# A change to a kernel

A Trainium2 kernel in raw Bass. Each change is traced through the code before it is run; then its result is given, and at the end why.

## The inputs

From the reference program:

~~~python
kernel_name = 'mk_decoder_preln_d1_seqx_r4_34b5cd'
~~~

The reference program's inputs, by name, type and shape:

~~~text
x: float32 [8, 512, 256]
ctx_768: float32 [8, 512, 192]
L0_attn_Wq: float32 [256, 512]
L0_attn_Wk: float32 [256, 512]
L0_attn_Wv: float32 [256, 512]
L0_attn_Wo: float32 [512, 256]
L0_xattn_Wq: float32 [256, 256]
L0_xattn_bq: float32 [256]
L0_xattn_Wk: float32 [192, 256]
L0_xattn_bk: float32 [256]
L0_xattn_Wv: float32 [192, 256]
L0_xattn_bv: float32 [256]
L0_xattn_Wo: float32 [256, 256]
L0_xattn_bo: float32 [256]
L0_ffn_Wr: float32 [256, 8]
L0_ffn_br: float32 [8]
L0_ffn_W_up: float32 [4, 256, 682]
L0_ffn_b_up: float32 [4, 682]
L0_ffn_W_down: float32 [8, 682, 256]
L0_ffn_b_down: float32 [8, 256]
~~~

## The kernel

This version passes the check below. Parts that the changes do not touch are left out, as marked.

~~~python
from contextlib import ExitStack
import concourse.bass as bass
from concourse import mybir
F32, BF16, F16 = mybir.dt.float32, mybir.dt.bfloat16, mybir.dt.float16
U32, I32 = mybir.dt.uint32, mybir.dt.int32
ALU = mybir.AluOpType
ACT = mybir.ActivationFunctionType
AX = mybir.AxisListType
P = 128
SHIFT_UNIT = 64.0
MASKED = -1.0e30
LN_EPS = 1e-5
RSQRT_BITS = float(0x5F3759DF)
NEWTON_STEPS = 3
NEWTON_OPS = 4 * NEWTON_STEPS
# ... lines 16 to 21 stand in the diff
    dve.tensor_scalar(v, var, LN_EPS, None, ALU.add).then_inc(semaphore, 1)
    dve.wait_ge(semaphore, before + 1)
    dve.tensor_scalar(y.bitcast(U32), v.bitcast(U32), 1, None, ALU.logical_shift_right).then_inc(semaphore, 1)
    dve.tensor_scalar(neg_half, v, -0.5, None, ALU.mult).then_inc(semaphore, 1)
    dve.wait_ge(semaphore, before + 3)
    dve.tensor_scalar(y.bitcast(I32), y.bitcast(I32), -1.0, RSQRT_BITS, ALU.mult, ALU.add).then_inc(semaphore, 1)
def newton(pool, y, neg_half, one_half, t, semaphore, before):
    n = before
    for _ in range(NEWTON_STEPS):
        for out, in0, in1, op in ((t, y, y, ALU.mult), (t, t, neg_half, ALU.mult), (t, t, one_half, ALU.add),
                                  (y, y, t, ALU.mult)):
            pool.tensor_tensor(out, in0, in1, op).then_inc(semaphore, 1)
            n = n + 1
            pool.wait_ge(semaphore, n)
# ... lines 36 to 44 stand in the diff
        for b in range(batches):
# ... lines 46 to 55 stand in the diff
    def prologue(self):
# ... lines 57 to 75 stand in the diff
            out += [("tr", i) for i in range(4 if self.cross else 2)]
        return out
    def at(self, section, *key):
        if isinstance(section, (str, int)):
            return self.table[(section,) + key]
        bank, one = self.table[(1,) + key]
        again, two = self.table[(2,) + key]
        assert bank == again
        return bank, section * (two - one) + (2 * one - two)
def attention(nc, stack, name, cross, x, src, weights, consts):
    B, NT, C = x.shape[1], x.shape[2], x.shape[3]
    last_batch = B - 1
    CD = 16 if cross else 32
    CK = src.shape[-1]
    KT = [(0, P), (1, CK - P)]
    NV = 16 * CD
    SCALE = 0.25
    WID = [512] * 4 if cross else [512, 384, 256, 128]
    Q0 = [512 - w for w in WID]
# ... lines 95 to 101 stand in the diff
    PER_UNIT = 16 * RESTACKS
    PROJECTED = projected_after(cross)
    WEIGHTS = 4 * TILES + (16 if cross else 3)
    ident, mask_qk, mask_kq, ident_b = consts["ident"], consts["mask_qk"], consts["mask_kq"], consts["ident_b"]
    def sb(n, shape, dt=F32):
        return stack.enter_context(nc.sbuf_tensor(f"{name}_{n}", shape, dt))
    def ps(n, shape):
        return stack.enter_context(nc.psum_tensor(f"{name}_{n}", shape, F32))
    def sem(n):
        return stack.enter_context(nc.semaphore(f"{name}_{n}"))
    wq = sb("wq", [P, 2, 16 * CD])
    wk = sb("wk", [P, 2, 16 * CD])
    wv = sb("wv", [P, 2, NV])
    wo = sb("wo", [P, 4, C])
# ... lines 116 to 122 left out
    qh, ql, kh, kl = (sb(n, [P, TILES, 512], F16) for n in ("qh", "ql", "kh", "kl"))
    qs = sb("qs", [P, 4, 4, 512], F16)
    ks = sb("ks", [P, 4, 4, 512], F16)
    rowmax = sb("rowmax", [P, 2, 16])
    shift_h = sb("shift_h", [16, 2, P], F16)
# ... lines 128 to 150 stand in the diff
    ln_stats, ln_aggr, ln_rstd, xn_ready = sem("ln_stats"), sem("ln_aggr"), sem("ln_rstd"), sem("xn_ready")
    hi_ready = sem("hi_ready")
    restacked = {w: [sem(f"{w}_restacked{g}") for g in range(4)] for w in "qk"}
# ... lines 154 to 161 stand in the diff
    def turns(b, g):
        return 2 * b + g // 2
    def wait(eng, semaphore, value):
        if not isinstance(value, int) or value > 0:
            eng.wait_ge(semaphore, value)
    def fill(eng, use):
        bank, n = use
        wait(eng, free[bank], n)
        return work[bank]
    def filled(eng, use):
        bank, n = use
        eng.wait_ge(full[bank], n + 1)
        return work[bank]
    def freed(eng, use):
        eng.wait_ge(free[use[0]], use[1] + 1)
    N_TR = 4 if cross else 2
    def last_transposes(b, section):
        if isinstance(b, int) and b == 0:
            return [banks.at("pro", "tr", i) for i in range(N_TR)]
# ... lines 181 to 186 stand in the diff
            to = dst[SPLIT * s:SPLIT * s + SPLIT, g, :, :]
            for r in range(32 // CD):
                row = 32 * g + CD * r
                eng.dma_start(to if CD == 32 else to.rearrange("p (t r) n -> p r t n", t=2)[:, r],
                              part[row:row + CD, :, :]).then_inc(restacked[what][g], 16)
    def steps(eng, emit, prologue, epilogue):
        prologue()
        for g in range(4):
            emit(0, g, True, False)
        with eng.Fori(1, last_batch) as b:
            for g in range(4):
                emit(b, g, False, False)
        for g in range(4):
            emit(last_batch, g, False, True)
        epilogue()
    block = stack.enter_context(nc.Block())
    @block.sync
    def _(sp):
        if not cross:
            sp.dma_start(x[:, 0, :, :], src[0].rearrange("(t p) c -> p t c", p=P)).then_inc(first_loaded, 16)
        for w_sb, w, tiles in ((wq, weights["Wq"], [(0, P), (1, P)]), (wk, weights["Wk"], KT)):
            for t, rows in tiles:
                columns = w[t * P:t * P + rows, :].rearrange("p (g m k) -> p m g k", g=4, k=32)
                for m in range(TILES):
                    sp.dma_start(w_sb[0:rows, t, m * P:(m + 1) * P].rearrange("p (g k) -> p g k", g=4), columns[:, m])\
                      .then_inc(weights_loaded, 16)
# ... lines 213 to 219 stand in the diff
            for b_sb, w in ((bq, weights["bq"]), (bk, weights["bk"])):
                for g in range(4):
                    sp.dma_start(b_sb[32 * g:32 * g + 32, :], w[64 * g:64 * g + 64].rearrange("(t k) -> k t", t=2),
                                 allow_slow_non_contiguous=True).then_inc(weights_loaded, 16)
            sp.dma_start(bv[:, :], weights["bv"].rearrange("(a n) -> a n", a=1).to_broadcast([P, NV])).then_inc(weights_loaded, 16)
            sp.dma_start(bo[:, :], weights["bo"].rearrange("(a n) -> a n", a=1).to_broadcast([P, C])).then_inc(weights_loaded, 16)
        else:
            sp.dma_start(wo[:, :, :], weights["Wo"].rearrange("(g p) n -> p g n", p=P)).then_inc(weights_loaded, 16)
        def load_context(b):
            if not (isinstance(b, int) and b == 0):
                transposed(sp, b - 1)
            sp.dma_start(ctx_in[:, :, 0:CK], src[b].rearrange("(t p) c -> p t c", p=P)).then_inc(src_loaded, 16)
        def place_shift(b, g, section, key):
            freed(sp, banks.at(section, *key, "mt"))
            for r, part in enumerate((shift_h, shift_l)):
                sp.dma_start(qs[SHIFT_ROW + r:SHIFT_ROW + r + 1, g, :, :].rearrange("p j (i c) -> p (j i) c", c=P),
                             part[:, g % 2, :]).then_inc(shift_placed[g % 2], 16)
# ... lines 237 to 268 stand in the diff
            for b in range(1, B):
                wait(pool, src_loaded, 16 * (b - 1))
                pool.dma_start(x[:, b, :, :], src[b].rearrange("(t p) c -> p t c", p=P)).then_inc(src_loaded, 16)
        pool.memset(qs[:, :, :, :], 0.0).then_inc(consts_set, 1)
        pool.memset(ks[:, :, :, :], 0.0).then_inc(consts_set, 1)
        pool.wait_ge(consts_set, 2)
        pool.memset(ks[SHIFT_ROW:SHIFT_ROW + 2, :, :, :], SHIFT_UNIT).then_inc(consts_set, 1)
# ... lines 276 to 281 stand in the diff
            pool.memset(val[:, :, :, CD:], 1.0).then_inc(consts_set, 1)
            pool.wait_ge(weights_loaded, 16 * WEIGHTS)
        def deviations(b):
# ... lines 285 to 291 left out
        def prologue():
            deviations(0)
        def emit(b, g, first, last):
# ... lines 295 to 298 left out
    def _(pe):
        def transposes(b, section, g):
            pe.wait_ge(xn_ready, 4 * b + 4)
            for c in range(2):
                use = banks.at(section, *g, "tr", c)
                dst = fill(pe, use)
                for i in range(NT):
                    ins = pe.transpose(dst[:, i * P:(i + 1) * P], xn[:, i, c * P:(c + 1) * P], ident[:, :])
                ins.then_inc(full[use[0]], 1)
            if cross:
                pe.wait_ge(src_loaded, 16 * b + 16)
                for c, rows in KT:
                    use = banks.at(section, *g, "tr", 2 + c)
                    dst = fill(pe, use)
                    for i in range(NT):
                        ins = pe.transpose(dst[:, i * P:(i + 1) * P], ctx_in[:, i, c * P:(c + 1) * P], ident[:, :])
                    ins.then_inc(full[use[0]], 1)
        def project(b, tile, section, key):
            if tile == 0:
                for use in last_transposes(b, section)[-2:]:
                    freed(pe, use)
            for what, w in (("q", wq), ("k", wk)):
                use = banks.at(section, *key, what, tile)
                dst = fill(pe, use)
                tiles = KT if what == "k" else [(0, P), (1, P)]
                act = kvT if what == "k" else xnT
                for t, rows in tiles:
# ... lines 326 to 337 stand in the diff
                                start=True, stop=cross)
                if not cross:
                    ins = pe.matmul(dst[:, i * P:w], ident_b[:, :], mask_qk[:, :], start=False, stop=True)
# ... lines 341 to 348 stand in the diff
                pe.wait_ge(shift_placed[g % 2], SHIFT_DMA * turns(b, g) + SHIFT_DMA)
            wait(pe, exp_done, 8 * unit(b, g) + 2 * j + half - 1)
            for kb in (2 * half, 2 * half + 1):
                at = OFF[kb] - 1024 * half
                dst = score[half][:, at:at + WID[kb]]
                ins = pe.matmul(dst, ks[0:STACK, g, j, kb * P:(kb + 1) * P], qs[0:STACK, g, j, Q0[kb]:512],
                                start=True, stop=cross)
                if not cross:
                    ins = pe.matmul(score[half][:, at:at + P], ident_b[:, :], mask_kq[:, :], start=False, stop=True)
            ins.then_inc(scores_ready, 1)
        def weigh(b, g, kb, section=None):
# ... lines 360 to 366 stand in the diff
            cols = slice(Q0[kb], 512)
            for j in range(4):
                lhs = val[:, kb, 4 * g + j, :] if cross else val[:, kb, (4 * g + j) * CD:(4 * g + j + 1) * CD]
                ins = pe.matmul(out_ps[32 * j:32 * j + 32, cols], lhs, probs[:, g % 2, j, OFF[kb]:OFF[kb] + WID[kb]],
                                start=kb == 0, stop=kb == 3, tile_position=(0, 32 * j))
            if kb == 3 and cross:
                ins.then_inc(pv_done, 1)
        def add_up(b, g, kb):
            for j in range(4):
                ins = pe.matmul(sum_ps[32 * j:32 * j + 32, Q0[kb]:512], consts["ones"][:, 0:32],
                                probs[:, g % 2, j, OFF[kb]:OFF[kb] + WID[kb]],
# ... lines 378 to 388 stand in the diff
                dst = fill(pe, use)
                tiles = (2 * n, 2 * n + 1) if cross else (n,)
                for m, i in enumerate(tiles):
                    for t, rows in KT:
# ... lines 393 to 400 stand in the diff
                for m in range(2):
                    i = 2 * n + m
                    for g in range(4):
                        ins = pe.matmul(dst[:, m * C:(m + 1) * C], attT[:, g, i * P:(i + 1) * P], wo[:, g, :],
                                        start=g == 0, stop=g == 3)
# ... lines 406 to 426 stand in the diff
                if begun:
                    weigh(*ahead(b, g, -1), j, b)
# ... lines 429 to 442 stand in the diff
                transposes(b + 1, b, (g,))
        def epilogue():
            for kb in range(4):
# ... lines 446 to 454 stand in the diff
        def high_parts(b, tile, section, key):
            if tile == 0 and not (isinstance(b, int) and b == 0):
                for r in restacked.values():
                    act.wait_ge(r[3], PER_UNIT * b)
            for what, dst in (("q", qh), ("k", kh)):
                use = banks.at(section, *key, what, tile)
                ps_ = filled(act, use)
                if cross:
                    bias = (bq if what == "q" else bk)[:, tile:tile + 1]
# ... lines 464 to 486 stand in the diff
            for n in range(V_USES):
                use = banks.at(section, g, "v", n)
                ps_ = filled(act, use)
                act.activation(val[:, n, :], ps_[:, :], ACT.Copy).then_inc(free[use[0]], 1)
        def keep_transposed(b, section, g):
            for c in range(4 if cross else 2):
                use = banks.at(section, *g, "tr", c)
                ps_ = filled(act, use)
                dst, rows = (xnT, P) if c < 2 else (ctxT, KT[c - 2][1])
                act.activation(dst[0:rows, c % 2, :], ps_[0:rows, :], ACT.Copy).then_inc(free[use[0]], 1)
        def prologue():
            if cross:
                act.wait_ge(weights_loaded, 16 * WEIGHTS)
            keep_transposed(0, "pro", ())
            for t in range(TILES):
# ... lines 502 to 522 stand in the diff
        def statistics(b):
            if not cross:
                if isinstance(b, int) and b == 0:
# ... lines 526 to 536 left out
        def layer_norm(b):
            dve.wait_ge(ln_rstd, NEWTON_OPS * b + NEWTON_OPS)
            if not (isinstance(b, int) and b == 0):
                transposed(dve, b - 1)
            for i in range(NT):
                dve.tensor_scalar(xn[:, i, :], x[:, b, i, :], meanvar[:, i, 0:1], rstd[:, i:i + 1],
                                  ALU.subtract, ALU.mult).then_inc(xn_ready, 1)
        def low_parts(b, tile, section, key):
            for m, (what, hi, lo) in enumerate((("q", qh, ql), ("k", kh, kl))):
                use = banks.at(section, *key, what, tile)
                dve.wait_ge(hi_ready, 2 * (TILES * b + tile) + m + 1)
                if cross:
                    bias = (bq if what == "q" else bk)[:, tile:tile + 1]
                    ins = dve.scalar_tensor_tensor(out=lo[:, tile, :], in0=work[use[0]][:, :], scalar=bias,
                                                   in1=hi[:, tile, :], op0=ALU.add, op1=ALU.subtract)
# ... lines 552 to 560 stand in the diff
                ins.then_inc(free[use[0]], 1)
        def shift_low(b, g, section, key):
            use = banks.at(section, *key, "mt")
# ... lines 564 to 580 stand in the diff
                use = banks.at(section, g, "v", n)
                ps_ = filled(dve, use)
                for m in range(2):
                    ins = dve.tensor_tensor(val[:, 2 * n + m, :, 0:CD],
                                            ps_[:, m * NV:(m + 1) * NV].rearrange("p (h d) -> p h d", h=16),
                                            bv[:, :].rearrange("p (h d) -> p h d", h=16), ALU.add)
                ins.then_inc(free[use[0]], 1)
        def residual(b, section, key):
            if cross:
                dve.wait_ge(bo_added, b + 1)
            for n in range(2):
                use = banks.at(section, *key, "wo", n)
                ps_ = filled(dve, use)
                xs = x[:, b, 2 * n:2 * n + 2, :].rearrange("p t c -> p (t c)")
                dve.tensor_tensor(xs, xs, ps_[:, :], ALU.add).then_inc(free[use[0]], 1)
        def prologue():
# ... lines 597 to 599 left out
            layer_norm(0)
            for t in range(TILES):
                low_parts(0, t, "pro", ())
# ... lines 603 to 629 stand in the diff
    B, NT, C = x.shape[1], x.shape[2], x.shape[3]
    T = B * NT
    E = a["L0_ffn_W_down"].shape[0]
# ... lines 633 to 636 left out
    Q = CAP // P
# ... lines 638 to 641 left out
    HI, LO = CAP // 32, 32
    BITS = 30
    outer = stack
    rows = nc.dram_tensor("token_rows", [T * P, ROW], F32).ap()
    def sb(n, shape, dt=F32, s=None):
        return (s or outer).enter_context(nc.sbuf_tensor("ffn_" + n, shape, dt))
    def sem(n):
        return outer.enter_context(nc.semaphore("ffn_" + n))
# ... lines 650 to 653 left out
    ident = sb("ident", [P, P])
    mid = sb("mid", [P, FT, CAP])
    down_cleared, up_loaded, down_loaded = sem("down_cleared"), sem("up_loaded"), sem("down_loaded")
    DOWN_DMAS = 3 * E
    UP_DMAS = 2 + GROUPS
    x_stored, rows_stored, gates_stored = sem("x_stored"), sem("rows_stored"), sem("gates_stored")
    with ExitStack() as s:
# ... lines 661 to 670 left out
        ones_b, before = sb2("ones_b", [P, P], BF16), sb2("before", [P, P], BF16)
# ... lines 672 to 677 left out
        count, need = sb2("count", [P, E]), sb2("need", [P, E])
# ... lines 679 to 692 left out
        consts_made, const_steps, router_loaded = sem("consts_made"), sem("const_steps"), sem("router_loaded")
        ln_stats, ln_aggr, ln_guess, ln_rstd, xn_ready = (sem(n) for n in ("ln_stats", "ln_aggr", "ln_guess", "ln_rstd", "xn_ready"))
        turned, turned_kept, logits_done, logits_kept = (sem(n) for n in ("turned", "turned_kept", "logits_done", "logits_kept"))
        chain, shifted, exps_done, gates_ready = (sem(n) for n in ("chain", "shifted", "exps_done", "gates_ready"))
        over_ready, over_counted, search, mask_ready, mask_counted = (
            sem(n) for n in ("over_ready", "over_counted", "search", "mask_ready", "mask_counted"))
        picks_ready, picked, folded_ready, idx_turned, idx_ready = (
            sem(n) for n in ("picks_ready", "picked", "folded_ready", "idx_turned", "idx_ready"))
        with nc.Block() as block:
            @block.sync
            def _(sp):
# ... lines 704 to 729 left out
                sp.wait_ge(x_stored, 16 * B)
                sp.wait_ge(rows_stored, 16 * B)
                sp.wait_ge(gates_stored, 16)
            @block.gpsimd
            def _(pool):
# ... lines 735 to 742 left out
                step(pool.affine_select(out=ident[:, :], in_=ident[:, :], compare_op=ALU.not_equal, fill=1.0, base=0,
                                        pattern=[[-1, P]], channel_multiplier=1))
                step(pool.memset(ones_b[:, :], 1.0))
                step(pool.memset(before[:, :], 1.0))
                step(pool.affine_select(out=before[:, :], in_=before[:, :], compare_op=ALU.is_gt, fill=0.0, base=0,
                                        pattern=[[1, P]], channel_multiplier=-1))
                step(pool.memset(diag[:, :, :], 1.0))
                step(pool.affine_select(out=diag[:, :, :], in_=diag[:, :, :], compare_op=ALU.is_ge, fill=0.0, base=0,
                                        pattern=[[-HI, E], [0, LO]], channel_multiplier=1))
                step(pool.affine_select(out=diag[:, :, :], in_=diag[:, :, :], compare_op=ALU.is_ge, fill=0.0, base=HI - 1,
                                        pattern=[[HI, E], [0, LO]], channel_multiplier=-1))
# ... lines 754 to 768 left out
            def _(dve):
# ... lines 770 to 783 left out
                with dve.Fori(0, B) as b:
                    for i in range(NT):
                        dve.tensor_scalar(xn[:, b, i, :], x[:, b, i, :], meanvar[:, 4 * b + i, 0:1],
                                          rstd[:, bass.ds(4 * b + i, 1)], ALU.subtract, ALU.mult).then_inc(xn_ready, 1)
# ... lines 788 to 792 left out
                dve.wait_ge(logits_kept, B)
                step(dve.tensor_reduce(red[:, :], logits[:, :, :], AX.X, ALU.max))
                dve.tensor_tensor(logits[:, :, :], logits[:, :, :], red[:, :].unsqueeze(2).broadcast_to([P, T, E]),
                                  ALU.subtract).then_inc(shifted, 1)
# ... lines 797 to 799 left out
                dve.tensor_tensor(gates[:, :, :], logits[:, :, :], red[:, :].unsqueeze(2).broadcast_to([P, T, E]),
                                  ALU.mult).then_inc(gates_ready, 1)
# ... lines 802 to 806 left out
                with dve.Fori(0, BITS) as k:
# ... lines 808 to 817 left out
                    dve.scalar_tensor_tensor(out=trial[:, :], in0=count[:, :], scalar=float(CAP), in1=trial[:, :],
                                             op0=ALU.is_ge, op1=ALU.mult).then_inc(search, 1)
# ... lines 820 to 839 left out
                dve.tensor_scalar(over[:, :, :], sel[:, :, :], 1.0, None, ALU.mult).then_inc(mask_ready, 1)
# ... lines 841 to 849 left out
                dve.wait_ge(rows_stored, 16 * B)
# ... lines 851 to 868 left out
            def _(act):
                with act.Fori(0, B) as b:
                    for c in range(2):
                        act.wait_ge(turned, 2 * b + c + 1)
                        act.activation(xT[:, c, :], turn_ps[c][:, :], ACT.Copy).then_inc(turned_kept, 1)
                act.wait_ge(shifted, 1)
                act.activation(logits[:, :, :], logits[:, :, :], ACT.Exp).then_inc(exps_done, 1)
            @block.tensor
            def _(pe):
# ... lines 878 to 917 left out
                pe.transpose(idxT_ps[0:LO, 0:P], folded[:, :], ident[:, :]).then_inc(idx_turned, 1)
    taken = [sb(f"taken{i}", [P, Q, ROW]) for i in range(2)]
    takenT = sb("takenT", [P, 2, CAP])
    made = [sb(f"made{i}", [P, Q, C]) for i in range(2)]
# ... lines 922 to 924 left out
    gathered = [sem(f"gathered{i}") for i in range(2)]
    added, turned2, turned2_kept, up_done, silu_done, down_done, made_ready = (
        sem("e_" + n) for n in ("added", "turned", "turned_kept", "up_done", "silu_done", "down_done", "made_ready"))
    out_rows = out.rearrange("b n c -> (b n) c")
    with nc.Block() as block:
        @block.gpsimd
        def _(pool):
# ... lines 932 to 940 left out
            for e in range(E):
# ... lines 942 to 945 left out
                for q in range(Q):
                    pool.wait_ge(made_ready, Q * e + q + 1)
                    pool.indirect_dma_start(
                        out=out_rows, out_offset=bass.IndirectOffsetOnAxis(ap=idx[:, e * Q + q:e * Q + q + 1], axis=0),
                        in_=made[e % 2][:, q, :], in_offset=None, compute_op=ALU.add).then_inc(added, 16)
            pool.wait_ge(added, 16 * Q * E)
        @block.tensor
        def _(pe):
            def turn(e):
# ... lines 955 to 1000 left out
        def _(dve):
# ... lines 1002 to 1007 left out
            for e in range(E):
# ... lines 1009 to 1012 left out
                for q in range(Q):
                    n = Q * e + q
                    dve.wait_ge(down_done, n + 1)
                    dve.tensor_scalar(made[e % 2][:, q, :], down_ps[n % 2][:, 0:C], taken[e % 2][:, q, C + e:C + e + 1],
                                      None, ALU.mult).then_inc(made_ready, 1)
# ... lines 1018 to 1024 stand in the diff
    with nc.Block() as block:
        @block.gpsimd
        def _(pool):
            for n, v in (("ident", 0.0), ("spread", 0.0), ("ident_b", 0.0), ("mask_qk", 0.0), ("mask_kq", 0.0),
                         ("ones", 1.0)):
                pool.memset(c[n][:, :], v).then_inc(cleared, 1)
            pool.wait_ge(cleared, 6)
            for n in ("ident", "ident_b"):
# ... lines 1033 to 1045 stand in the diff
    with ExitStack() as whole:
        x = whole.enter_context(nc.sbuf_tensor("x_sb", [P, B, N // P, C], F32))
        with ExitStack() as s:
            consts = make_consts(nc, s)
            with ExitStack() as phase:
                attention(nc, phase, "self", False, x, a["x"], {n: a["L0_attn_" + n] for n in ("Wq", "Wk", "Wv", "Wo")}, consts)
            if until >= 2:
                with ExitStack() as phase:
                    attention(nc, phase, "cross", True, x, a["ctx_768"],
                          {n: a["L0_xattn_" + n] for n in ("Wq", "Wk", "Wv", "Wo", "bq", "bk", "bv", "bo")}, consts)
        if until < 3:
            st = whole.enter_context(nc.semaphore("st"))
            with nc.Block() as block:
                @block.sync
                def _(sp):
                    for b in range(B):
                        sp.dma_start(out[b].rearrange("(t p) c -> p t c", p=P), x[:, b, :, :]).then_inc(st, 16)
                    sp.wait_ge(st, 16 * B)
# ... lines 1064 to 1085 left out
~~~

## The check

Each version is built for the chip and then run in the instruction-level simulator with its race detector on. The run must end, and the outputs must be finite and agree with the reference within bounds. A version can fail by a data race, a semaphore race, a deadlock, NaN or inf, wrong values, a read of memory that it has not written, or a refusal by the build. The simulator fills memory that was never written with NaN and refuses most reads of bytes that still belong to an earlier tile.

## Change 1, to the kernel above

~~~diff
--- before.py
+++ after.py
@@ -16,6 +16,7 @@
 SHIFT_ROW = 96
 STACK = 98
 SHIFT_DMA = 2 * 16
+RINV_SCALE = 1024.0
 def ahead(b, g, d):
     return b + (g + d) // 4, (g + d) % 4
 def guess(dve, y, v, neg_half, var, semaphore, before):
@@ -36,9 +37,9 @@
 def projected_after(cross):
     return [1, 3] if cross else [0, 1, 2, 3]
 class WorkBanks:
-    def __init__(self, cross, batches):
+    def __init__(self, cross, batches, banks):
         self.cross, self.batches = cross, batches
-        self.table, self.count = {}, [0, 0]
+        self.table, self.count = {}, [0] * banks
         self.turn = 0
         for key in self.prologue():
             self._add(("pro",) + key)
@@ -46,10 +47,10 @@
             for g in range(4):
                 for key in self.step(b, g):
                     self._add((b, g) + key)
-        for key in (("wo", 0), ("wo", 1)):
+        for key in (("sp", 0), ("sp", 1), ("wo", 0), ("wo", 1)):
             self._add(("epi",) + key)
     def _add(self, key):
-        bank = self.turn % 2
+        bank = self.turn % len(self.count)
         self.turn += 1
         self.table[key] = (bank, self.count[bank])
         self.count[bank] += 1
@@ -57,19 +58,27 @@
         out = [("tr", i) for i in range(4 if self.cross else 2)]
         for n in range(2 if self.cross else 4):
             out += [("q", n), ("k", n)]
-        return out + [("mx", j, i) for j in range(4) for i in range(4)] + [("mt",)]
+        return out + [("mx", j, i) for j in range(4) for i in range(4)] + [("mt",)] + [("mx", 4, i) for i in range(4)]
     def step(self, b, g):
         last = b == self.batches - 1
         out = []
         for j in range(4):
-            if not (last and g == 3):
-                out += [("mx", j, i) for i in range(4)]
-            if j == 0 and g == 1 and b >= 1:
+            head = (j + 1) % 4
+            if j < 3 and not (last and g == 3):
+                out += [("mx", head, i) for i in range(4)]
+            if j == 3:
+                if not (last and g >= 2):
+                    out += [("mx", 0, 0)]
+                if not (last and g == 3):
+                    out += [("mt",)]
+                if not (last and g >= 2):
+                    out += [("mx", 0, i) for i in range(1, 4)]
+            if j == 0 and g == 2 and b >= 1:
                 out += [("wo", 0), ("wo", 1)]
             if g == 1 and not last and j in projected_after(self.cross):
                 out += [("q", projected_after(self.cross).index(j)), ("k", projected_after(self.cross).index(j))]
-        if not (last and g == 3):
-            out += [("mt",)]
+        if b >= 1 or g >= 2:
+            out += [("sp",)]
         if g == 0:
             out += [("v", i) for i in range(2 if self.cross else 4)]
         if g == 0 and not last:
@@ -95,7 +104,8 @@
     OFF = [0, 512, 1024, 1536] if cross else [0, 512, 1024, 1280]
     EXP = [1024, 1024] if cross else [896, 384]
     SPLIT = CD
-    banks = WorkBanks(cross, B)
+    WORK = 3 if cross else 2
+    banks = WorkBanks(cross, B, WORK)
     V_USES = 2 if cross else 4
     TILES = 16 * CD // P
     RESTACKS = 3 * (2 if cross else 1)
@@ -128,23 +138,27 @@
     shift_l = sb("shift_l", [16, 2, P], F16)
     probs = sb("probs", [P, 2, 4, 2048])
     attT = sb("attT", [P, 4, 512])
-    rinv = sb("rinv", [P, 512])
+    raw = sb("raw", [P, 512])
+    sums_c, rinv_c = sb("sums_c", [P, 16]), sb("rinv_c", [P, 16])
+    rinv_cs = sb("rinv_cs", [P, 2, 16], F16)
+    rinv_rows = sb("rinv_rows", [P, 512], F16)
     if cross:
         ctx_in = sb("ctx_in", [P, NT, 2 * P])
         ctxT = sb("ctxT", [P, 2, 512])
         val = sb("val", [P, 4, 16, 32])
-        raw = sb("raw", [P, 512])
         bq, bk = sb("bq", [P, 2]), sb("bk", [P, 2])
         bv, bo = sb("bv", [P, NV]), sb("bo", [P, C])
     else:
         val = sb("val", [P, 4, NV])
+        sums = sb("sums", [P, 512])
     kvT = ctxT if cross else xnT
-    work = [ps("work0", [P, 512]), ps("work1", [P, 512])]
+    work = [ps(f"work{i}", [P, 512]) for i in range(WORK)]
     score = [ps("score0", [P, 1024]), ps("score1", [P, 1024])]
     out_ps = ps("out_ps", [P, 512])
-    sum_ps = ps("sum_ps", [P, 512])
-    full = [sem("work0_filled"), sem("work1_filled")]
-    free = [sem("work0_freed"), sem("work1_freed")]
+    if not cross:
+        sum_ps = ps("sum_ps", [P, 512])
+    full = [sem(f"work{i}_filled") for i in range(WORK)]
+    free = [sem(f"work{i}_freed") for i in range(WORK)]
     weights_loaded, consts_set = sem("weights_loaded"), sem("consts_set")
     first_loaded, src_loaded = sem("first_loaded"), sem("src_loaded")
     ln_guess = sem("ln_guess")
@@ -154,8 +168,8 @@
     shift_hi = sem("shift_hi")
     shift_placed = [sem("shift_placed0"), sem("shift_placed1")]
     scores_ready, exp_done = sem("scores_ready"), sem("exp_done")
-    pv_done, raw_ready, sums_ready = sem("pv_done"), sem("raw_ready"), sem("sums_ready")
-    rinv_ready, norm_done = sem("rinv_ready"), sem("norm_done")
+    pv_done, raw_ready, sums_moved = sem("pv_done"), sem("raw_ready"), sem("sums_moved")
+    rinv_steps, rinv_placed = sem("rinv_steps"), sem("rinv_placed")
     bo_added = sem("bo_added")
     def unit(b, g):
         return 4 * b + g
@@ -181,6 +195,10 @@
         return [banks.at(section, 0, "tr", i) for i in range(N_TR)]
     def transposed(eng, b):
         eng.wait_ge(hi_ready, 2 * TILES * b + 1)
+    def maxima_of(j, g, last):
+        if j < 3:
+            return None if last and g == 3 else (1, j + 1)
+        return None if last and g >= 2 else (2, 0)
     def restack(eng, what, g):
         dst, parts = (qs, (qh, qh, ql)) if what == "q" else (ks, (kh, kl, kh))
         for s, part in enumerate(parts):
@@ -213,7 +231,7 @@
         for t, rows in KT:
             sp.dma_start(wv[0:rows, t, :], weights["Wv"][t * P:t * P + rows, :]).then_inc(weights_loaded, 16)
         if cross:
-            sp.wait_ge(consts_set, 6)
+            sp.wait_ge(consts_set, 7)
             for j in range(4):
                 sp.dma_start(wo[32 * j:32 * j + CD, :, :], weights["Wo"].rearrange(
                     "(g j r) n -> j r g n", g=4, j=4)[j]).then_inc(weights_loaded, 16)
@@ -237,32 +255,53 @@
         def prologue():
             if cross:
                 load_context(0)
-            sp.wait_ge(consts_set, 4)
+            sp.wait_ge(consts_set, 5)
             freed(sp, banks.at("pro", "k", TILES - 1))
             for g in range(3):
-                for what in "qk":
-                    restack(sp, what, g)
+                restack(sp, "q", g)
+                restack(sp, "k", g)
             place_shift(0, 0, "pro", ())
+        def gather_sums(b, g):
+            sp.wait_ge(raw_ready, unit(b, g) + 1)
+            sp.dma_start(sums_c[:, :], raw[CD:P:32, :] if cross else sums[0:P:32, :]).then_inc(sums_moved, 16)
+        def place_reciprocals(b, g):
+            sp.wait_ge(rinv_steps, 3 * unit(b, g) + 3)
+            for part in range(2):
+                sp.dma_start(rinv_rows[4 * part:4 * part + 4, :], rinv_cs[:, part, :]).then_inc(rinv_placed, 16)
         def emit(b, g, first, last):
             u = unit(b, g)
+            summed = not (first and g < 2)
+            if summed:
+                gather_sums(*ahead(b, g, -2))
             if g == 0:
+                if not first:
+                    restack(sp, "k", 2)
                 wait(sp, scores_ready, 8 * u)
-                for what in "qk":
-                    restack(sp, what, 3)
-                if cross and not last:
-                    load_context(b + 1)
+                restack(sp, "q", 3)
             if g == 2 and not last:
                 freed(sp, banks.at(b, 1, "k", TILES - 1))
-                for slot in range(2):
-                    for what in "qk":
-                        restack(sp, what, slot)
+                restack(sp, "q", 0)
+                restack(sp, "k", 0)
+            if g == 3 and not last:
+                restack(sp, "k", 1)
+            if summed:
+                place_reciprocals(*ahead(b, g, -2))
             if g == 3 and not last:
                 sp.wait_ge(scores_ready, 8 * u)
-                for what in "qk":
-                    restack(sp, what, 2)
+                restack(sp, "q", 2)
             if not (last and g == 3):
                 place_shift(*ahead(b, g, 1), b, (g,))
-        steps(sp, emit, prologue, lambda: None)
+            if g == 0:
+                restack(sp, "k", 3)
+            if g == 2 and not last:
+                restack(sp, "q", 1)
+            if cross and g == 1 and not last:
+                load_context(b + 1)
+        def epilogue():
+            for g in (2, 3):
+                gather_sums(last_batch, g)
+                place_reciprocals(last_batch, g)
+        steps(sp, emit, prologue, epilogue)
     @block.gpsimd
     def _(pool):
         if not cross:
@@ -276,6 +315,8 @@
         pool.wait_ge(consts_set, 3)
         pool.memset(one_half[:, :], 1.5).then_inc(consts_set, 1)
         pool.wait_ge(consts_set, 4)
+        pool.memset(rinv_rows[:, :], 0.0).then_inc(consts_set, 1)
+        pool.wait_ge(consts_set, 5)
         if cross:
             pool.memset(ctx_in[:, :, CK:], 0.0).then_inc(consts_set, 1)
             pool.memset(wo[:, :, :], 0.0).then_inc(consts_set, 1)
@@ -326,12 +367,12 @@
                     ins = pe.matmul(dst[:, :], w[0:rows, t, tile * P:(tile + 1) * P], act[0:rows, t, :],
                                     start=t == 0, stop=t == 1)
                 ins.then_inc(full[use[0]], 1)
-        def maxima(b, g, j, section, key, tiles=range(4)):
+        def maxima(b, g, j, section, key, tiles=range(4), key_head=None):
             for i in tiles:
                 if j == 0 and i == 0:
                     for r in restacked.values():
                         pe.wait_ge(r[g], PER_UNIT * b + PER_UNIT)
-                use = banks.at(section, *key, "mx", j, i)
+                use = banks.at(section, *key, "mx", j if key_head is None else key_head, i)
                 dst = fill(pe, use)
                 w = 512 if cross else (i + 1) * P
                 ins = pe.matmul(dst[:, 0:w], qs[0:SHIFT_ROW, g, j, i * P:(i + 1) * P], ks[0:SHIFT_ROW, g, j, 0:w],
@@ -341,8 +382,10 @@
                 ins.then_inc(full[use[0]], 1)
         def turn_maxima(b, g, section, key):
             use = banks.at(section, *key, "mt")
+            last_maximum = banks.at(section, *key, "mx", 3, 3)
             dst = fill(pe, use)
-            freed(pe, banks.at(section, *key, "mx", 3, 3))
+            if use[0] != last_maximum[0]:
+                freed(pe, last_maximum)
             pe.transpose(dst[0:16, 0:P], rowmax[:, g % 2, :], ident[:, :]).then_inc(full[use[0]], 1)
         def scores(b, g, j, half):
             if j == 0 and half == 0:
@@ -360,7 +403,7 @@
             u = unit(b, g)
             if kb == 0:
                 pe.wait_ge(exp_done, 8 * u + 8)
-                wait(pe, raw_ready if cross else norm_done, u)
+                wait(pe, raw_ready, u)
                 if g == 0:
                     for n in (V_USES - 2, V_USES - 1):
                         freed(pe, banks.at(section, 0, "v", n))
@@ -378,11 +421,10 @@
                                 start=kb == 0, stop=kb == 3, tile_position=(0, 32 * j))
             if kb == 3:
                 ins.then_inc(pv_done, 1)
-        def spread_sums(b, g):
-            u = unit(b, g)
-            pe.wait_ge(raw_ready, u + 1)
-            wait(pe, norm_done, u)
-            pe.matmul(sum_ps[:, :], consts["spread"][:, :], raw[:, :], start=True, stop=True).then_inc(sums_ready, 1)
+        def spread(b, g, use):
+            pe.wait_ge(rinv_placed, 32 * unit(b, g) + 32)
+            dst = fill(pe, use)
+            pe.matmul(dst[:, :], consts["spread"][:, :], rinv_rows[:, :], start=True, stop=True).then_inc(full[use[0]], 1)
         def values(b, g, section):
             for n in range(V_USES):
                 use = banks.at(section, g, "v", n)
@@ -393,8 +435,8 @@
                         ins = pe.matmul(dst[:, m * NV:(m + 1) * NV], kvT[0:rows, t, i * P:(i + 1) * P],
                                         wv[0:rows, t, :], start=t == 0, stop=t == 1)
                 ins.then_inc(full[use[0]], 1)
-        def project_out(b, section, key):
-            pe.wait_ge(norm_done, 4 * b + 4)
+        def project_out(b, section, key, last_spread):
+            freed(pe, last_spread)
             for n in range(2):
                 use = banks.at(section, *key, "wo", n)
                 dst = fill(pe, use)
@@ -406,21 +448,25 @@
                 ins.then_inc(full[use[0]], 1)
         def prologue():
             pe.wait_ge(weights_loaded, 16 * WEIGHTS)
-            pe.wait_ge(consts_set, 7 if cross else 4)
+            pe.wait_ge(consts_set, 8 if cross else 5)
             transposes(0, "pro", ())
             for t in range(TILES):
                 project(0, t, "pro", ())
             for j in range(4):
                 maxima(0, 0, j, "pro", ())
             turn_maxima(0, 0, "pro", ())
+            maxima(0, 1, 0, "pro", (), key_head=4)
         def emit(b, g, first, last):
-            more, begun = not (last and g == 3), not (first and g == 0)
+            begun = not (first and g == 0)
             for j in range(4):
                 def tile(i):
-                    if more:
-                        maxima(*ahead(b, g, 1), j, b, (g,), (i,))
+                    if maxima_of(j, g, last):
+                        d, head = maxima_of(j, g, last)
+                        maxima(*ahead(b, g, d), head, b, (g,), (i,))
                 tile(0)
                 scores(b, g, j, 0)
+                if j == 3 and not (last and g == 3):
+                    turn_maxima(*ahead(b, g, 1), b, (g,))
                 tile(1)
                 scores(b, g, j, 1)
                 tile(2)
@@ -429,14 +475,12 @@
                 tile(3)
                 if begun and not cross:
                     add_up(*ahead(b, g, -1), j)
-                if j == 0 and g == 1 and not first:
-                    project_out(b - 1, b, (g,))
+                if j == 0 and g == 2 and not first:
+                    project_out(b - 1, b, (g,), banks.at(b, 1, "sp"))
                 if g == 1 and not last and j in PROJECTED:
                     project(b + 1, PROJECTED.index(j), b, (g,))
-            if more:
-                turn_maxima(*ahead(b, g, 1), b, (g,))
-            if cross and begun:
-                spread_sums(*ahead(b, g, -1))
+            if not (first and g < 2):
+                spread(*ahead(b, g, -2), banks.at(b, g, "sp"))
             if g == 0:
                 values(b, g, b)
             if g == 0 and not last:
@@ -446,9 +490,9 @@
                 weigh(last_batch, 3, kb)
                 if not cross:
                     add_up(last_batch, 3, kb)
-            if cross:
-                spread_sums(last_batch, 3)
-            project_out(last_batch, "epi", ())
+            for g in (2, 3):
+                spread(last_batch, g, banks.at("epi", "sp", g - 2))
+            project_out(last_batch, "epi", (), banks.at("epi", "sp", 1))
         steps(pe, emit, prologue, epilogue)
     @block.scalar
     def _(act):
@@ -464,23 +508,24 @@
                     act.activation(dst[:, tile, :], ps_[:, :], ACT.Identity, bias=bias).then_inc(hi_ready, 1)
                 else:
                     act.activation(dst[:, tile, :], ps_[:, :], ACT.Copy).then_inc(hi_ready, 1)
-        def exps(b, g, j):
+        def exps(b, g, j, half):
             u = unit(b, g)
-            if j == 0:
+            if j == 0 and half == 0:
                 wait(act, pv_done, u - 1)
-            for half in range(2):
-                act.wait_ge(scores_ready, 8 * u + 2 * j + half + 1)
-                act.activation(probs[:, g % 2, j, 1024 * half:1024 * half + EXP[half]], score[half][:, 0:EXP[half]],
-                               ACT.Exp, scale=SCALE).then_inc(exp_done, 1)
+            act.wait_ge(scores_ready, 8 * u + 2 * j + half + 1)
+            act.activation(probs[:, g % 2, j, 1024 * half:1024 * half + EXP[half]], score[half][:, 0:EXP[half]],
+                           ACT.Exp, scale=SCALE).then_inc(exp_done, 1)
         def shift_high(b, g, section, key):
             use = banks.at(section, *key, "mt")
             ps_ = filled(act, use)
             wait(act, shift_placed[g % 2], SHIFT_DMA * turns(b, g))
             act.activation(shift_h[:, g % 2, :], ps_[0:16, 0:P], ACT.Copy, scale=-1.0 / SHIFT_UNIT).then_inc(shift_hi, 1)
-        def copy_raw(b, g):
-            u = unit(b, g)
-            act.wait_ge(pv_done, u + 1)
-            wait(act, norm_done, u)
+        def copy_raw(b, g, spread_before=None):
+            act.wait_ge(pv_done, unit(b, g) + 1)
+            if spread_before:
+                freed(act, spread_before)
+            if not cross:
+                act.activation(sums[:, :], sum_ps[:, :], ACT.Copy)
             act.activation(raw[:, :], out_ps[:, :], ACT.Copy).then_inc(raw_ready, 1)
         def keep_values(b, g, section):
             wait(act, pv_done, 4 * b)
@@ -502,21 +547,23 @@
                 high_parts(0, t, "pro", ())
             shift_high(0, 0, "pro", ())
         def emit(b, g, first, last):
+            if not (first and g < 2):
+                before = ahead(b, g, -1)
+                copy_raw(*ahead(b, g, -2), None if first and g == 2 else banks.at(*before, "sp"))
             for j in range(4):
-                exps(b, g, j)
+                exps(b, g, j, 0)
+                if j == 3 and not (last and g == 3):
+                    shift_high(*ahead(b, g, 1), b, (g,))
+                exps(b, g, j, 1)
                 if g == 1 and not last and j in PROJECTED:
                     high_parts(b + 1, PROJECTED.index(j), b, (g,))
-            if not (last and g == 3):
-                shift_high(*ahead(b, g, 1), b, (g,))
-            if cross and not (first and g == 0):
-                copy_raw(*ahead(b, g, -1))
             if g == 0 and not cross:
                 keep_values(b, g, b)
             if g == 0 and not last:
                 keep_transposed(b + 1, b, (g,))
         def epilogue():
-            if cross:
-                copy_raw(last_batch, 3)
+            copy_raw(last_batch, 2, banks.at(last_batch, 3, "sp"))
+            copy_raw(last_batch, 3, banks.at("epi", "sp", 0))
         steps(act, emit, prologue, epilogue)
     @block.vector
     def _(dve):
@@ -552,9 +599,9 @@
                 else:
                     ins = dve.tensor_tensor(lo[:, tile, :], work[use[0]][:, :], hi[:, tile, :], ALU.subtract)
                 ins.then_inc(free[use[0]], 1)
-        def maxima(b, g, j, section, key):
-            for i in range(4):
-                use = banks.at(section, *key, "mx", j, i)
+        def maxima(b, g, j, section, key, tiles=range(4), key_head=None):
+            for i in tiles:
+                use = banks.at(section, *key, "mx", j if key_head is None else key_head, i)
                 ps_ = filled(dve, use)
                 w = 512 if cross else (i + 1) * P
                 ins = dve.tensor_reduce(rowmax[:, g % 2, 4 * j + i:4 * j + i + 1], ps_[:, 0:w], AX.X, ALU.max)
@@ -564,17 +611,18 @@
             dve.wait_ge(shift_hi, unit(b, g) + 1)
             dve.scalar_tensor_tensor(out=shift_l[:, g % 2, :], in0=work[use[0]][0:16, 0:P], scalar=-1.0 / SHIFT_UNIT,
                                      in1=shift_h[:, g % 2, :], op0=ALU.mult, op1=ALU.subtract).then_inc(free[use[0]], 1)
-        def normalise(b, g, section=None):
+        def reciprocals(b, g):
             u = unit(b, g)
-            if cross:
-                dve.wait_ge(sums_ready, u + 1)
-            else:
-                dve.wait_ge(pv_done, u + 1)
-            dve.reciprocal(rinv[:, :], sum_ps[:, :]).then_inc(rinv_ready, 1)
-            dve.wait_ge(rinv_ready, u + 1)
-            if g == 0 and not (isinstance(b, int) and b == 0):
-                filled(dve, banks.at(section, 1, "wo", 1))
-            dve.tensor_tensor(attT[:, g, :], (raw if cross else out_ps)[:, :], rinv[:, :], ALU.mult).then_inc(norm_done, 1)
+            dve.wait_ge(sums_moved, 16 * u + 16)
+            dve.reciprocal(rinv_c[:, :], sums_c[:, :]).then_inc(rinv_steps, 1)
+            dve.wait_ge(rinv_steps, 3 * u + 1)
+            dve.tensor_scalar(rinv_cs[:, 0, :], rinv_c[:, :], RINV_SCALE, None, ALU.mult).then_inc(rinv_steps, 1)
+            dve.wait_ge(rinv_steps, 3 * u + 2)
+            dve.scalar_tensor_tensor(out=rinv_cs[:, 1, :], in0=rinv_c[:, :], scalar=RINV_SCALE, in1=rinv_cs[:, 0, :],
+                                     op0=ALU.mult, op1=ALU.subtract).then_inc(rinv_steps, 1)
+        def normalise(b, g, use):
+            ps_ = filled(dve, use)
+            dve.tensor_tensor(attT[:, g, :], raw[:, :], ps_[:, :], ALU.mult).then_inc(free[use[0]], 1)
         def keep_values(b, g, section):
             wait(dve, pv_done, 4 * b)
             for n in range(V_USES):
@@ -603,27 +651,35 @@
             for j in range(4):
                 maxima(0, 0, j, "pro", ())
             shift_low(0, 0, "pro", ())
+            maxima(0, 1, 0, "pro", (), key_head=4)
         def emit(b, g, first, last):
-            more = not (last and g == 3)
             if g == 0 and not last:
                 statistics(b + 1)
             for j in range(4):
-                if more:
-                    maxima(*ahead(b, g, 1), j, b, (g,))
-                if j == 0 and g == 1 and not first:
+                def some(tiles):
+                    if maxima_of(j, g, last):
+                        d, head = maxima_of(j, g, last)
+                        maxima(*ahead(b, g, d), head, b, (g,), tiles)
+                some((0,))
+                if j == 3 and not (last and g == 3):
+                    shift_low(*ahead(b, g, 1), b, (g,))
+                some((1, 2, 3))
+                if j == 0 and g == 2 and not first:
                     residual(b - 1, b, (g,))
+                if j == 1 and g == 0 and not last:
+                    layer_norm(b + 1)
+                if j == 1 and not (first and g < 2):
+                    reciprocals(*ahead(b, g, -2))
                 if g == 1 and not last and j in PROJECTED:
                     low_parts(b + 1, PROJECTED.index(j), b, (g,))
-                if j == 1 and g == 0 and not last:
-                    layer_norm(b + 1)
-            if more:
-                shift_low(*ahead(b, g, 1), b, (g,))
-            if not (first and g == 0):
-                normalise(*ahead(b, g, -1), b)
+            if not (first and g < 2):
+                normalise(*ahead(b, g, -2), banks.at(b, g, "sp"))
             if g == 0 and cross:
                 keep_values(b, g, b)
         def epilogue():
-            normalise(last_batch, 3)
+            for g in (2, 3):
+                reciprocals(last_batch, g)
+                normalise(last_batch, g, banks.at("epi", "sp", g - 2))
             residual(last_batch, "epi", ())
         steps(dve, emit, prologue, epilogue)
 def expert_choice(nc, stack, x, a, out):
@@ -1018,7 +1074,7 @@
 def make_consts(nc, stack):
     def sb(n, shape, dt=F32):
         return stack.enter_context(nc.sbuf_tensor(n, shape, dt))
-    c = {"ident": sb("ident", [P, P]), "ones": sb("ones", [P, P]), "spread": sb("spread", [P, P]),
+    c = {"ident": sb("ident", [P, P]), "ones": sb("ones", [P, P]), "spread": sb("spread", [P, P], F16),
          "ident_b": sb("ident_b", [P, P], BF16), "mask_qk": sb("mask_qk", [P, P], BF16),
          "mask_kq": sb("mask_kq", [P, P], BF16)}
     cleared, made = stack.enter_context(nc.semaphore("cleared")), stack.enter_context(nc.semaphore("made"))
@@ -1033,13 +1089,15 @@
                 pool.affine_select(out=c[n][:, :], in_=c[n][:, :], compare_op=ALU.not_equal, fill=1.0, base=0,
                                    pattern=[[-1, P]], channel_multiplier=1).then_inc(made, 1)
             s = c["spread"][:, :].rearrange("p (j m) -> p j m", j=4)
-            pool.affine_select(out=s, in_=s, compare_op=ALU.not_equal, fill=1.0, base=-16,
-                               pattern=[[-32, 4], [0, 32]], channel_multiplier=1).then_inc(made, 1)
+            for n, base in enumerate((0, -4)):
+                pool.affine_select(out=s, in_=s, compare_op=ALU.not_equal, fill=1.0 / RINV_SCALE, base=base,
+                                   pattern=[[-1, 4], [0, 32]], channel_multiplier=1).then_inc(made, 1)
+                pool.wait_ge(made, 3 + n)
             pool.affine_select(out=c["mask_qk"][:, :], in_=c["mask_qk"][:, :], compare_op=ALU.is_ge, fill=MASKED,
                                base=0, pattern=[[-1, P]], channel_multiplier=1).then_inc(made, 1)
             pool.affine_select(out=c["mask_kq"][:, :], in_=c["mask_kq"][:, :], compare_op=ALU.is_ge, fill=MASKED,
                                base=0, pattern=[[1, P]], channel_multiplier=-1).then_inc(made, 1)
-            pool.wait_ge(made, 5)
+            pool.wait_ge(made, 6)
     return c
 def decoder_block(nc, a, out, until=3):
     B, N, C = a["x"].shape
~~~

### Trace

1. Hunks in order.
- `RINV_SCALE`; `WorkBanks` takes a bank count; new table order, with `sp` uses, `mx 4` in the prologue and `wo` at g==2.
- `WORK` is 3 (cross) or 2 (self).
- SBUF: `rinv` is replaced by `raw`, `sums_c`, `rinv_c`, `rinv_cs`, `rinv_rows`, `sums`. PSUM: `sum_ps` exists in self only.
- Semaphores: `sums_moved`, `rinv_steps`, `rinv_placed` come in; `sums_ready`, `rinv_ready`, `norm_done` go.
- SP: `gather_sums`, `place_reciprocals`, restacks split per q/k, `load_context` moved, an epilogue.
- Pool: `memset(rinv_rows)`, `consts_set` counts raised by one.
- PE: maxima one head ahead, `turn_maxima` inside j==3, `spread`, `project_out` at g==2.
- ACT: `exps` per half, `copy_raw` two units late. DVE: `reciprocals`, `normalise` by bank.
- Consts: `spread` in F16, `made` up to 6.

2. PSUM space. Cross: 3 work + 4 score + 1 out = 8 banks. Self: 2 + 4 + 1 + 1 = 8. Both fit in the eight 2 KiB banks.

3. Does `assert bank == again` hold? A middle batch has per g 12 + 5 maxima/mt uses and 1 `sp`, so 72 for four g. Cross adds wo 2, q/k 4, v 2, tr 4: 84 = 3 x 28. Self adds 2 + 8 + 4 + 2: 88 = 2 x 44. The bank repeats in both. For `banks.at(*before, "sp")` at g=0 the section is b-1. Between (0,3,sp) and (1,3,sp) lie the same uses as between (1,3) and (2,3), so the linear form also holds at 0.

4. Does PE issue in table order? Prologue: tr, q/k, mx 0..3, mt, mx 4, as listed. Step: heads 1, 2, 3 at j=0..2; then `tile(0)`, `turn_maxima`, tiles 1..3; `sp` after the loop, then v, tr. Epilogue: sp 0, sp 1, wo 0, wo 1. They match. In `turn_maxima`, when both uses share a bank, `fill` on that bank already requires `mx 3,3` to be freed.

5. Is `raw` or `sums` overwritten too early? `copy_raw(u)` runs in ACT step u+2 and waits for the freed `sp` of step u+1, which is `spread(u-1)`. DVE frees that after reading `raw`, and its fill required `rinv_placed`, `rinv_steps` and `sums_moved` of u-1, so the DMA read of `sums` has landed too. The chain covers both buffers. The `sums` activation has no increment of its own; ACT is strict FIFO, and the following `raw` activation on it carries `raw_ready`.

6. `out_ps` and `sum_ps`: `weigh(u)` waits for `raw_ready` >= u, so copies of u-1 have ended. `attT`: `normalise(b,0)` at step (b,2) waits for a fill that PE issues after `project_out(b-1)`. The removed wait on `wo 1` is thereby replaced. `rinv_rows`: placement u needs DVE's `reciprocals(u)`, issued after `normalise(u-1)` waited for the spread to complete.

7. Constants. `rinv_rows` makes `consts_set` 5, `ctx_in` 6, `wo` 7, `val` 8; SP waits for 7 and PE for 8 in cross. `spread` has 1/1024 at p == j and p == j+4, matching rows 0..3 high and 4..7 low. `made`: ident 1, ident_b 2, spread 3 and 4, masks 5 and 6. All agree.

8. Restacks. q2 for batch b+1 goes out at (b,3) after `scores_ready` >= 8u, so `scores(b,2)` is over. k2 follows at (b+1,0). q3 follows after the 8u wait and k3 after `place_shift`. `high_parts` waits only for slot 3, but its `filled` q use comes from PE after `maxima(b,2)` head 0 at (b,0), which waited for both slot-2 semaphores. The sources are covered.

9. The moved context load. Before, SP in the g==0 step issued `load_context(b + 1)` ahead of `place_shift`. Now it is `if cross and g == 1 and not last: load_context(b + 1)`, at the very end of `emit`. Who needs it? PE runs, in the g==0 step, `if g == 0 and not last:` `transposes(b + 1, b, (g,))`, and inside for cross `pe.wait_ge(src_loaded, 16 * b + 16)`. For b=0 the argument is 1, so the wait is `src_loaded` >= 32.

10. Values for the first trips, cross phase. SP prologue: `load_context(0)` gives `src_loaded` 16. SP `emit(0,0)`: q3, `place_shift(0,1)` on mt of (0,0), k3. No context load. SP `emit(0,1)`: `summed` is false, no restack; then `place_shift(*ahead(0,1,1), 0, (1,))`, whose first line is `freed(sp, banks.at(0, 1, "mt"))`. Only after it stands `load_context(1)`.

11. Can that mt be freed? It is filled by PE's `turn_maxima` at j==3 of `emit(0,1)`. PE first has to leave `emit(0,0)`, whose last action is `transposes(1, 0, (0,))`. It does the two `xn` transposes, then stands at `src_loaded` >= 32 with the value 16. PE never reaches `emit(0,1)`, DVE's `shift_low` never frees the mt, and SP never reaches the load.

12. Is there another source of `src_loaded`? The Pool increments shown sit with the `x[:, b]` loads that belong to `if not cross:`. In cross only `load_context` raises it. Could `last` avoid the path? `emit(0, ...)` passes `last=False`. Semaphore waits hold an engine's in-order queue, so PE cannot skip ahead. The cycle is PE -> SP load -> SP `place_shift` -> PE mt. It closes on every schedule.

13. Does self stop sooner? There `load_context` is not called and `transposes` does not wait for `src_loaded`. Its j==1 `reciprocals(u-2)` waits for SP's `gather_sums`, first in SP's step u, fed by ACT's `copy_raw` at the start of its step u; nothing circular shows. The regrouped DMAs ([4,512] to [128,16]) have equal element counts, as with the existing `place_shift` pair of unequal shapes.

14. Weighing. Steps 2 to 8 and 13 close. The circular wait of steps 9 to 12 is certain in cross attention's first batch, before any output. The forecast is that the kernel hangs there.

Verdict before the run: it deadlocks (chance of passing: 3 in 100).

### Result

The version deadlocked.

~~~text
DeadlockException: Deadlock detected!
simulate(): machine quiescent with 24 timeline(s) still parked — deadlock:
  core 0 I-3988: parked on SemWait { wait: SyncWait { sync_type: semaphore, id: 139, ant_name: Some("cross_work1_freed"), wait_mode: sem_ge_imm, wait_value: Some(23), wait_reg: None }, receive_overhead_ns: 0 }
  core 0 I-4333: parked on SemWait { wait: SyncWait { sync_type: semaphore, id: 145, ant_name: Some("cross_ln_guess"), wait_mode: sem_ge_reg, wait_value: None, wait_reg: Some("Pool_tmp_4330") }, receive_overhead_ns: 35 }
  core 0 I-4580: parked on SemWait { wait: SyncWait { sync_type: semaphore, id: 144, ant_name: Some("cross_src_loaded"), wait_mode: sem_ge_imm, wait_value: Some(32), wait_reg: None }, receive_overhead_ns: 12 }
  core 0 I-5856: parked on SemWait { wait: SyncWait { sync_type: semaphore, id: 137, ant_name: Some("cross_work2_filled"), wait_mode: sem_ge_imm, wait_value: Some(17), wait_reg: None }, receive_overhead_ns: 8 }
  core 0 I-6418: parked on SemWait { wait: SyncWait { sync_type: semaphore, id: 136, ant_name: Some("cross_work1_filled"), wait_mode: sem_ge_imm, wait_value: Some(18), wait_reg: None }, receive_overhead_ns: 7 }
[cut]
~~~

## Trying a fix

Steps 9 to 12 found it: `cross_src_loaded` 32 is PE's wait in `transposes(1, 0, (0,))`, and `cross_work1_freed` 23 is SP's on the mt of (0, 1), ahead of `load_context(1)`. The load must precede that wait, so it belongs in step g==0. The list is cut.

~~~diff
--- before.py
+++ after.py
@@ -296,5 +296,5 @@
             if g == 2 and not last:
                 restack(sp, "q", 1)
-            if cross and g == 1 and not last:
+            if cross and g == 0 and not last:
                 load_context(b + 1)
         def epilogue():
~~~

At the end of SP's g==0 step, the waits before the load need only work that PE issues before `transposes(b + 1, ...)`: the mt of (b, 0) is turned at j==3. The wait on `hi_ready` still orders the overwrite of `ctx_in` after batch b's transposes, and no count or space changes. The remaining risk is a second cross-attention fault or wrong values that the hang hid; three-bank order and the reciprocal chain look sound. Chance of passing: 88 in 100.

The patched version passed the check.

The run confirms that the moved load was the only fault this check finds; the patched version was not run on a chip. One changed condition cures the circular wait and adds no wait. `load_context(b + 1)` gives up its place in the g==1 step, yet stays behind the g==0 step's `place_shift`, whose `mt` PE turns before `transposes(b + 1, b, (g,))`. The try's "so it belongs in step g==0" is too strict: by the code, the head of the g==1 step, ahead of `gather_sums` and `place_shift`, would also break the cycle (not run).

## Why change 1 failed

The rule comes from the code: a wait that cannot reach its count without an increment queued behind work that the waiter does only after the wait, directly or through other engines, never ends. Before the change the load stood in the g==0 step ahead of `place_shift`, which kept the order sound. A chip would hang too (not run): the Trainium skill on debugging hangs lists unsatisfiable semaphore waits as a cause.

The trace in hindsight. The forecast of the deadlock was right, for the right cause, and steps 9 to 12 decided it. Recounted, 72, 84 = 3 x 28, 88 = 2 x 44 and the 8 PSUM banks hold. The patched version keeps the lines weighed in steps 2 to 8 and 13 and passes, which settles those doubts for the simulator only. Step 5 leans on strict FIFO for the `sums` activation, which has no increment; whether its write has landed on a chip when `raw_ready` rises is not run. Step 12 says that in cross only `load_context` raises `src_loaded`; some of Pool's lines are left out, but the run bears the step out where it matters, since PE stays parked at `cross_src_loaded` 32.

To carry over. When a load, or any other instruction that raises a semaphore, moves later in an in-order queue, list the waits now ahead of it and check that none needs, directly or through other engines, work that an engine does only after waiting for that increment; run the first batch with real semaphore values.
